# A change to a kernel

A Trainium2 kernel in raw Bass. Each change is traced through the code before it is run; then its result is given, and at the end why.

## The inputs

From the reference program:

~~~python
kernel_name = 'mk_gnn_preln_d4_gnn_r8_60ff62'
~~~

The reference program's inputs, by name, type and shape:

~~~text
x: float32 [6250, 160]
src: int32 [100000]
dst: int32 [100000]
edge_attr_10: float32 [100000, 10]
edge_attr_16: float32 [100000, 16]
edge_attr_3: float32 [100000, 3]
edge_attr_4: float32 [100000, 4]
edge_attr_64: float32 [100000, 64]
edge_attr_8: float32 [100000, 8]
node_vec1: float32 [6250, 1]
node_vec1_n2: float32 [6250, 1]
node_vec1_n3: float32 [6250, 1]
L0_gnn_Wfc1: float32 [16, 64]
L0_gnn_Wfc2: float32 [64, 192]
L0_gnn_Wsc0: float32 [64, 64]
L0_gnn_Wsc1: float32 [32, 32]
L0_gnn_Wl1_0: float32 [64, 64]
L0_gnn_Wl1_1: float32 [32, 32]
L0_gnn_Wl2_s: float32 [96, 64]
L0_gnn_Wl2_v: float32 [96, 32]
L0_gnn_Wa: float32 [96, 1]
L1_gnn_Ws_sc_a: float32 [64, 64]
L1_gnn_Wv_sc_a: float32 [32, 32]
L1_gnn_Ws_sc_c: float32 [64, 64]
L1_gnn_Wv_sc_c: float32 [32, 32]
L1_gnn_Ws_l1_a: float32 [64, 64]
L1_gnn_Wv_l1_a: float32 [32, 32]
L1_gnn_Ws_l1_c: float32 [64, 64]
L1_gnn_Wv_l1_c: float32 [32, 32]
L1_gnn_W_fc1: float32 [10, 100]
L1_gnn_W_fc2: float32 [100, 192]
L1_gnn_Ws_l2_a: float32 [96, 96]
L1_gnn_Wv_l2_a: float32 [96, 96]
L1_gnn_Ws_l2_c: float32 [96, 96]
L1_gnn_Wv_l2_c: float32 [96, 96]
L1_gnn_Ws_l3: float32 [96, 64]
L1_gnn_Wv_l3: float32 [96, 32]
L2_gnn_W_skip0: float32 [64, 96]
L2_gnn_W_skip1: float32 [32, 32]
L2_gnn_W_nl0: float32 [64, 64]
L2_gnn_W_nl1: float32 [32, 32]
L2_gnn_W_fc1: float32 [64, 64]
L2_gnn_W_fc2: float32 [64, 224]
L2_gnn_W_out_s: float32 [96, 96]
L2_gnn_W_out_v: float32 [128, 32]
L3_gnn_Wsc0: float32 [64, 64]
L3_gnn_Wsc1: float32 [32, 32]
L3_gnn_Wl1_0: float32 [64, 64]
L3_gnn_Wl1_1: float32 [32, 32]
L3_gnn_Wfc1: float32 [8, 64]
L3_gnn_Wfc2: float32 [64, 64]
L3_gnn_Wfc3: float32 [64, 192]
L3_gnn_Wl2_s: float32 [96, 64]
L3_gnn_Wl2_v: float32 [96, 32]
L3_gnn_Wa: float32 [96, 1]
~~~

## The kernel

This version passes the check below. Parts that the changes do not touch are left out, as marked.

~~~python
from contextlib import ExitStack
import concourse.bass as bass
from concourse import mybir
ALU = mybir.AluOpType
ACT = mybir.ActivationFunctionType
F32 = mybir.dt.float32
I32 = mybir.dt.int32
I16 = mybir.dt.int16
AX_X = mybir.AxisListType.X
N, E, D = 6250, 100000, 160
S, V = 64, 32
P = 128
NT = -(-N // P)
NREST = N - (NT - 1) * P
EM = 780
EC = EM + 4
REST = P * EM
NLAST = E - REST - P
# ... lines 19 to 25 stand in the diff
OFF_BUCKET = 64 * P
HC = 4
RING = 4
ROUNDS = EC // (RING * HC)
# ... lines 30 to 33 left out
SLOT_OPS = 11
ROW_D = dict(w=40, a16=0, a10=16, a8=26, sh=34, dl=38, idx=39)
ROW_S = dict(w=71, a64=0, sh=64, dl=69, idx=70)
LAYERS = [
    dict(aw=385, xw=450, col=ROW_D["a16"], by_act=1, wn=192, rows=ROW_D, nout=161),
    dict(aw=384, xw=450, col=ROW_D["a10"], by_act=1, wn=192, rows=ROW_D, nout=320),
    dict(aw=480, xw=544, col=ROW_S["a64"], by_act=3, wn=224, rows=ROW_S, nout=192),
    dict(aw=384, xw=450, col=ROW_D["a8"], by_act=2, wn=192, rows=ROW_D, nout=161),
]
VM0, COUNT, CROSS = 96, 384, 384
PAIR_STEP = ROW_D["w"]
PAIR_ROWS = PAIR_STEP + ROW_D["sh"]
NC_IDENT, NC_TRI, NC_IOTA, NC_ONES, NC_BUCKET, NC_STEP = 0, 128, 256, 384, 512, 512 + NT
STEPC = -(-PAIRS // P)
# ... lines 48 to 58 left out
def gnn_kernel(nc, A, out):
    with ExitStack() as ctx:
        sem = lambda name: ctx.enter_context(nc.semaphore(name))
        rows_d = nc.dram_tensor("rows_by_dst", (SLOTS, ROW_D["w"]), F32).ap()
        rows_s = nc.dram_tensor("rows_by_src", (SLOTS, ROW_S["w"]), F32).ap()
        table = nc.dram_tensor("node_table", (NT * P, D), F32).ap()
# ... lines 65 to 68 left out
        top = [0]
        def cut(*shape):
            n = 1
            for s in shape:
                n *= s
            off = top[0]
            top[0] += n
            assert top[0] <= TOTAL, (top[0], TOTAL)
            v = arena[:, off:off + n]
            if len(shape) == 2:
                v = v.rearrange("p (a b) -> p a b", b=shape[1])
            elif len(shape) == 3:
                v = v.rearrange("p (a b c) -> p a b c", b=shape[1], c=shape[2])
            elif len(shape) == 4:
                v = v.rearrange("p (a b c d) -> p a b c d", b=shape[1], c=shape[2], d=shape[3])
            return v
        const = cut(NCONST)
        ident = const[:, NC_IDENT:NC_IDENT + P]
        tri = const[:, NC_TRI:NC_TRI + P]
        iota = const[:, NC_IOTA:NC_IOTA + P]
# ... lines 89 to 116 left out
        assert sort_top <= layer_base + NT * LAYERS[0]["aw"]
        top[0] = work_base
        vec_sq, vec_norm = cut(EC, 3), cut(3, EC)
        top[0] = work_base
        part_x = cut((NT + 1) // 2 * D)
        assert top[0] <= work_top
        PAY_W = ROW_S["w"] + 1
        keep = EC * 8 + RING * HC * PAY_W
        top[0] = TOTAL - keep
        KEPT = top[0]
        tail = cut(EC, 8)
        pay_s = [cut(HC, PAY_W) for _ in range(RING)]
        B = []
        for L, c in enumerate(LAYERS):
            top[0] = layer_base
            b = {}
            b["agg_off"] = top[0]
            b["agg"] = cut(NT, c["aw"])
            b["w1"] = {0: lambda: cut(128), 1: lambda: cut(2, 100), 2: lambda: cut(64), 3: lambda: cut(128)}[L]()
            b["w2"] = cut(c["wn"] if L == 1 else 2 * c["wn"])
            if L == 3:
                b["wmid"] = cut(128)
            b["ps"] = cut(256 if L == 1 else 160)
            b["pv"] = cut(384 if L == 1 else 192)
            b["oa"] = cut(c["nout"])
            b["om"] = cut(3, c["nout"])
            if L == 2:
# ... lines 144 to 163 stand in the diff
            b["hTv"] = [cut(P) for _ in range(2)]
            b["u"] = [cut(352) for _ in range(2)]
            b["utmp"] = [cut(320) for _ in range(2)]
            b["sk"] = [cut(192) for _ in range(2)]
            b["scal"] = [cut(8) for _ in range(2)]
            top[0] = rings
            b["_pad"] = cut(2 * D + 4 * P + 2 * 352 + 2 * 320 + 2 * 192 + 16)
            b["aggS"] = [cut(c["aw"]) for _ in range(2)]
            if L == 2:
                b["aTA"] = [cut(P) for _ in range(2)]
            b["aTB"] = [cut(4, P) for _ in range(2)]
# ... lines 175 to 180 stand in the diff
                assert top[0] <= KEPT
                top[0] = rings + 2 * D + 4 * P + 2 * 352 + 2 * 320 + 2 * 192 + 16
                st16, st10, st8, st4 = ([cut(CC, w) for _ in range(2)] for w in (16, 10, 8, 4))
                pay_d = [cut(CC, ROW_D["w"]) for _ in range(2)]
                adr = [cut(CC).bitcast(I32) for _ in range(2)]
                pay_rest = cut(2, ROW_D["w"])
                assert top[0] <= rings + 8000
            B.append(b)
        B[2]["ws"] = arena[:, B[2]["agg_off"] + 20000:B[2]["agg_off"] + 21280].rearrange("p (a b) -> p a b", b=640)
        bank = ctx.enter_context(nc.psum_tensor("bank", [P, 8, 512], F32))
# ... lines 191 to 196 stand in the diff
        x_in = sem("x_in")
        weights_in = sem("weights_in")
        prefilled_d, prefilled_s = sem("prefilled_d"), sem("prefilled_s")
# ... lines 200 to 216 left out
        rows_in = [sem(f"rows_in{i}") for i in range(4)]
        gath_in = [sem(f"gath_in{i}") for i in range(4)]
        prod_free = sem("prod_free")
        turned, turned_sb, hidden1, hidden1_sb, hidden2, hidden_sb = (
            sem(n) for n in ("turned", "turned_sb", "hidden1", "hidden1_sb", "hidden2", "hidden_sb"))
        e_scaled, dot_step = sem("e_scaled"), sem("dot_step")
        w_ready, first_products, copies_done, x_ready = sem("w_ready"), sem("first_products"), sem("copies_done"), sem("x_ready")
# ... lines 224 to 247 left out
        def weight_loads(L):
# ... lines 249 to 301 left out
            if L == 3:
                for g in range(2):
                    at = PAIR_STEP * g + c["col"]
                    r.append((b["w1"][at:at + 8, 64 * g:64 * g + 64], A["L3_gnn_Wfc1"]))
                    r.append((b["wmid"][64 * g:64 * g + 64, 64 * g:64 * g + 64], A["L3_gnn_Wfc2"]))
# ... lines 307 to 320 left out
        tile_at = lambda t: bass.ds(X0 + t * D, D)
        x_tile = lambda t: arena[:, tile_at(t)]
        def agg_tile(L, t):
            return arena[:, bass.ds(B[L]["agg_off"] + t * LAYERS[L]["aw"], LAYERS[L]["aw"])]
        def out_count(upto, s):
            tiles = NT - NT // 2 if s == 0 else NT // 2
            return sum(16 * tiles * (2 if L == 2 else 1) for L in range(upto))
# ... lines 328 to 334 stand in the diff
        mask_off = sq_off + NT
        ln_rstd_off = mask_off + 2 * NT + 3 * NT
        ln_bias_off = ln_rstd_off + NT
        def arena_col(off, t):
            return arena[:, off + t:off + t + 1] if isinstance(t, int) else arena[:, bass.ds(t + off, 1)]
        @block.sync
        def _(sp):
# ... lines 342 to 352 left out
            for name, at, w in (("edge_attr_16", ROW_D["a16"], 16), ("edge_attr_10", ROW_D["a10"], 10),
                                ("edge_attr_8", ROW_D["a8"], 8), ("edge_attr_4", ROW_D["sh"], 4)):
                sp.dma_start(pay_rest[:, 0, at:at + w], A[name][REST:REST + P, :]).then_inc(rest_in, 16)
                sp.dma_start(pay_rest[0:NLAST, 1, at:at + w], A[name][REST + P:E, :]).then_inc(rest_in, 16)
            def prefill(rows, w, landed):
                per = SLOTS * w // P
                whole = per // 2048
                flat = rows.rearrange("(p r) w -> p (r w)", p=P)
# ... lines 361 to 386 left out
            def load_payload(r, s):
                if not (isinstance(r, int) and r == 0):
                    sp.wait_ge(sent[s], r * (16 * HC))
                last = isinstance(r, int) and r == ROUNDS - 1 and s == RING - 1
                col = r * (RING * HC) + HC * s
# ... lines 392 to 397 left out
                sp.dma_start(pay_s[s][:, :, 64:PAY_W], tail[:, bass.ds(col, HC), :]).then_inc(payload_in[s], 16)
# ... lines 399 to 402 left out
            for L, c in enumerate(LAYERS):
# ... lines 404 to 415 left out
                def store(t, s, k):
                    sp.wait_ge(u_ready, k + 2)
                    sp.dma_start(table[bass.ds(t * P, P), :], b["u"][s][:, 0:D]).then_inc(table_out[s], 16)
                    if L == 2:
                        sp.dma_start(skip_dram[bass.ds(t * P, P), :], b["u"][s][:, 160:352]).then_inc(table_out[s], 16)
# ... lines 421 to 443 left out
                if L == 0:
                    sp.wait_ge(prefilled_s, 16 * -(-(SLOTS * ROW_S["w"] // P) // 2048))
                stage(sp, stage_of(L, 2))
                R = rows_s if L == 2 else rows_d
                w = c["rows"]["w"]
                per_quad = R.rearrange("(q p u) w -> p q (u w)", p=P, u=4)
                def load(q, s, k):
                    sp.wait_ge(x_ready, k)
                    sp.wait_ge(copies_done, k)
                    sp.dma_start(b["rows"][s].rearrange("p a b -> p (a b)"), per_quad[:, q, :] if isinstance(q, int) else
# ... lines 454 to 460 stand in the diff
                if moving:
                    load_iteration(0, first_round(L, "edges"))
                    with sp.Fori(1, moving) as i:
# ... lines 464 to 471 stand in the diff
                if L == 2:
                    def fetch(t, s, k):
                        if k is not None:
                            sp.wait_ge(o_y, k)
                        sp.dma_start(b["sk"][s], skip_dram[bass.ds(t * P, P), :]).then_inc(skip_in[s], 16)
# ... lines 477 to 488 left out
        def _(pool):
# ... lines 490 to 492 left out
            def scatter_rows(i, s):
                pool.wait_ge(payload_ready, i * 2 + (s + 1))
                pool.sem_inc(pool_steps, 1)
                for j in range(CC):
                    pool.indirect_dma_start(
                        out=rows_d, out_offset=bass.IndirectOffsetOnAxis(ap=adr[s][:, j:j + 1], axis=0),
                        in_=pay_d[s][:, j, :], in_offset=None).then_inc(scattered[s], 16)
            def scatter_rest():
                pool.wait_ge(rest_in, 16 * 8)
                pool.sem_inc(pool_steps, 1)
                pool.wait_ge(rest_ready, 1)
                pool.sem_inc(pool_steps, 1)
                for j, n in ((0, P), (1, NLAST)):
                    pool.indirect_dma_start(
                        out=rows_d, out_offset=bass.IndirectOffsetOnAxis(ap=addr_d[0:n, EM + j:EM + j + 1], axis=0),
                        in_=pay_rest[0:n, j, :], in_offset=None).then_inc(rest_scattered, 16)
            def send(s, j, r):
                last = isinstance(r, int) and r == ROUNDS - 1 and s == RING - 1
                if last and j > 1:
                    return
                n = (P, NLAST)[j] if last else P
                if j == 0:
                    pool.wait_ge(payload_in[s], r * 32 + (48 if last else 32))
                    pool.sem_inc(pool_steps, 1)
                w = ROW_S["w"]
                pool.indirect_dma_start(
                    out=rows_s, out_offset=bass.IndirectOffsetOnAxis(ap=pay_s[s].bitcast(I32)[0:n, j, w:w + 1], axis=0),
                    in_=pay_s[s][0:n, j, 0:w], in_offset=None).then_inc(sent[s], 16)
            def send_rounds(first, n):
# ... lines 522 to 526 left out
                for r in range(first + whole, first + n):
                    for s in range(RING):
                        for j in range(HC):
                            send(s, j, r)
            for L, c in enumerate(LAYERS):
                b = B[L]
                first = [b["w1"], b["w2"]] + ([b["wmid"]] if L == 3 else []) + [b["ws"], b["pv"], b["oa"], b["om"]] + ([b["oc"]] if L == 2 else [])
                for k, v in enumerate(first):
                    ins = pool.memset(v, 0.0)
                    if k == len(first) - 1:
                        ins.then_inc(agg_zero, 1)
                if L == 0:
                    pool.wait_ge(prefilled_d, 16 * -(-(SLOTS * ROW_D["w"] // P) // 2048))
                    pool.sem_inc(pool_steps, 1)
# ... lines 541 to 547 left out
                else:
# ... lines 549 to 552 left out
                    if L < 3:
                        send_rounds(first_round(L, "pre"), IN_PRE[L - 1])
                    if L == 2:
# ... lines 556 to 586 stand in the diff
                if L == 2:
                    def take(t, s, k):
                        pool.wait_ge(agg_T, k)
# ... lines 590 to 596 left out
        def _(act):
            act.wait_ge(const_in, 16)
            def load_chunk(k, s):
                for name, st in (("edge_attr_16", st16), ("edge_attr_10", st10), ("edge_attr_8", st8), ("edge_attr_4", st4)):
                    w = A[name].shape[1]
                    act.dma_start(st[s].rearrange("p c w -> p (c w)"),
                                  A[name][0:REST, :].rearrange("(p c) w -> p (c w)", c=EM)[:, bass.ds(k * (CC * w), CC * w)]).then_inc(stage_in[s], 16)
            def fill(i, s, more=True):
                k = i * 2 + s
                cols = bass.ds(k * CC, CC)
# ... lines 607 to 618 left out
                act.activation(pay_[:, :, r["sh"]:r["sh"] + 4], st4[s], ACT.Copy).then_inc(payload_ready, 1)
# ... lines 620 to 631 left out
            for L, c in enumerate(LAYERS):
# ... lines 633 to 645 left out
                act.activation(ln_rstd, ln_sq, ACT.Sqrt, bias=eps, scale=1.0 / D).then_inc(ln_b, 1)
# ... lines 647 to 650 left out
                def normed(t, s, k):
                    act.wait_ge(hT_ready, k)
                    act.activation(b["h"][s], x_tile(t), ACT.Relu, bias=arena_col(ln_bias_off, t),
                                   scale=arena_col(ln_rstd_off, t)).then_inc(h_ready, 1)
                def second(t, s, k):
                    act.wait_ge(f_ready, k)
                    act.activation(b["utmp"][s], bank[:, f_bank(L, s) + 1, 0:320], ACT.Copy, scale=arena_col(nv_off + NT, t)).then_inc(f_tmp, 1)
                NB = NT * L
                if L == 0:
                    r = ROW_D
                    act.wait_ge(slot_step[0], SLOT_OPS * (CHUNKS + 1) + 1)
                    act.activation(pay_rest[:, :, r["idx"]:r["idx"] + 1].bitcast(I32), idx_s[:, EM:EM + 2].rearrange("p (c o) -> p c o", o=1), ACT.Copy)
                    act.activation(pay_rest[:, :, r["dl"]:r["dl"] + 1], low_d[:, EM:EM + 2].rearrange("p (c o) -> p c o", o=1), ACT.Copy).then_inc(rest_ready, 1)
# ... lines 664 to 682 left out
                if L == 1:
                    for t in range(NT - 3, NT):
                        second(t, t % 2, NB + t + 1)
# ... lines 686 to 752 stand in the diff
                    act.activation(b["aggS"][s], agg_tile(L, t), ACT.Copy, scale=arena_col(recip_off, t) if L == 0 else 1.0).then_inc(agg_st, 1)
                def after(t, s, k):
                    if L == 1:
                        act.wait_ge(o_ready, k)
                        act.activation(b["utmp"][s][:, 0:160], bank[:, 4 + s, 160:320], ACT.Copy, scale=arena_col(mask_off + NT, t)).then_inc(o_tmp, 1)
# ... lines 758 to 780 left out
        def _(pe):
            pe.sem_inc(hT_ready, 2)
            pe.sem_inc(agg_T, 2)
# ... lines 784 to 789 left out
            for L, c in enumerate(LAYERS):
# ... lines 791 to 803 left out
                def turn_h(s, k):
                    pe.wait_ge(h_ready, k)
                    pe.transpose(bank[0:96, s, P:2 * P], b["h"][s][:, 64:160], ident)
                    pe.transpose(bank[0:64, s, 0:P], b["h"][s][:, 0:64], ident).then_inc(hT_ready, 1)
                def mix(s, k, kfree):
# ... lines 809 to 812 left out
                    both = lambda bk, half, o, n: bank[:, bk, 0:2 * half].rearrange("p (z w) -> p z w", z=2)[:, :, o:o + n]
# ... lines 814 to 827 left out
                    for s in range(2):
                        turn_h(1 - s, i * 2 + (NB + s + 2))
                        mix(s, i * 2 + (NB + s + 1), i * 2 + (NB + s + 1))
# ... lines 831 to 908 stand in the diff
                    a = b["aggS"][s]
                    if L == 2:
                        pe.transpose(bank[0:96, 2 * s, 0:P], a[:, CROSS:CROSS + 96], ident)
                    for v in range(4):
                        ins = pe.transpose(bank[0:96, 2 * s + 1, P * v:P * (v + 1)], a[:, 96 * v:96 * v + 96], ident)
# ... lines 914 to 940 left out
        @block.vector
        def _(dve):
            step = Count(dve_step)
# ... lines 944 to 951 stand in the diff
            dve.sem_inc(node_x, 2)
            dve.memset(idx_d[:, EM:ES], OFF_BUCKET).then_inc(off_set, 1)
            dve.memset(idx_s[:, EM:ES], OFF_BUCKET).then_inc(off_set, 1)
# ... lines 955 to 960 left out
            bval = lambda k: const[:, bass.ds(NC_BUCKET + k, 1)]
            scan_flat = scan_keep.rearrange("p k c -> p (k c)")
            for o, (idx, addr, low, landed) in enumerate(((idx_d, addr_d, low_d, idx_in), (idx_s, addr_s, low_s, idx_s_in))):
# ... lines 964 to 967 left out
                then(dve.tensor_scalar(low, itmp[1], 1.0, None, ALU.add))
# ... lines 969 to 971 left out
                def count(k, buf):
                    dve.tensor_scalar(buf[:, 0:EC], bucket[:, 0:EC], bval(k), 0.0, ALU.is_equal, ALU.add,
                                      accum_out=totals[:, bass.ds(k, 1)]).then_inc(dve_step, 1)
# ... lines 975 to 999 left out
                dve.sem_inc(done, 1)
                def chunk_slots(k, s):
                    cols, at = bass.ds(k * CC, CC), lambda n: k * SLOT_OPS + n + 1
# ... lines 1003 to 1008 left out
                    dve.tensor_tensor(hot[:, :, 1:CC + 1], bucket[:, cols].unsqueeze(1).to_broadcast([P, NT, CC]),
                                      bucket_p.unsqueeze(2).to_broadcast([P, NT, CC]), ALU.is_equal).then_inc(done, 1)
                    dve.wait_ge(done, at(2))
                    dve.tensor_tensor_scan(run.rearrange("p k c -> p (k c)"), scan_flat, hot.rearrange("p k c -> p (k c)"), 0.0,
                                           ALU.mult, ALU.add).then_inc(done, 1)
                    dve.wait_ge(done, at(3))
                    dve.tensor_tensor(own, hot[:, :, 1:CC + 1], run[:, :, 1:CC + 1], ALU.mult).then_inc(done, 1)
                    dve.wait_ge(done, at(4))
                    dve.tensor_reduce(slot_f, own.rearrange("p k c -> p c k"), AX_X, ALU.add).then_inc(done, 1)
# ... lines 1018 to 1038 left out
            dve.tensor_reduce(vec_norm[:, 0, :], vec_sq, AX_X, ALU.add).then_inc(vec_summed, 1)
# ... lines 1040 to 1051 left out
            half = (NT + 1) // 2
# ... lines 1053 to 1060 left out
            for L, c in enumerate(LAYERS):
                b = B[L]
                xw, wn = c["xw"], c["wn"]
# ... lines 1064 to 1067 left out
                if L:
                    sq3d = arena[:, b["agg_off"]:b["agg_off"] + NT * D].rearrange("p (t d) -> p t d", d=D)
                    means()
                    dve.tensor_tensor(sq3d, x, mean_of(0, NT), ALU.add).then_inc(ln_a, 1)
# ... lines 1072 to 1124 left out
                if L:
                    dve.wait_ge(ln_b, 2 * L)
                    dve.tensor_reduce(ln_sq, sq3d, AX_X, ALU.add).then_inc(ln_a, 1)
# ... lines 1128 to 1139 left out
                def finish(t, s, k, kout, ks):
                    dve.wait_ge(f_ready, k)
                    if kout is not None:
                        dve.wait_ge(table_out[s], kout)
                    u, f = b["u"][s], bank[:, f_bank(L, s), :]
                    if L == 1:
                        dve.wait_ge(f_tmp, ks)
                        dve.scalar_tensor_tensor(out=u[:, 0:320], in0=f[:, 0:320], scalar=arena_col(nv_off, t), in1=b["utmp"][s],
                                                 op0=ALU.mult, op1=ALU.add).then_inc(u_ready, 1)
                    elif L == 2:
                        dve.tensor_copy(u[:, 0:352], f[:, 0:352]).then_inc(u_ready, 1)
                    else:
                        dve.tensor_scalar(u[:, 0:320], f[:, 0:320], arena_col(nv_off, t), None, ALU.mult).then_inc(u_ready, 1)
                    if L != 2:
                        dve.wait_ge(u_ready, k + 2)
                        dve.tensor_tensor(x_tile(t), x_tile(t), u[:, 160:320], ALU.add)
# ... lines 1156 to 1160 left out
                with dve.Fori(0, NT // 2 - 1) as i:
                    for s in range(2):
                        evacuate(1 - s, i * 2 + (NB + s + 4))
# ... lines 1164 to 1191 stand in the diff
                    if L == 2:
# ... lines 1193 to 1230 stand in the diff
                if L == 0:
                    counts = b["agg"][:, :, COUNT]
                    then(dve.tensor_scalar(recip_count, counts, 1.0, None, ALU.max))
# ... lines 1234 to 1240 left out
                def result(t, s, k, ks, kk, k_skip):
# ... lines 1242 to 1244 left out
                    if L in (0, 3):
                        sc = b["scal"][s][:, 0:1]
                        dve.tensor_scalar(sc, o[:, 0:1], arena_col(sq_off, t), None, ALU.mult).then_inc(dve_step, 1)
                        dve.wait_ge(dve_step, ks)
                        dve.scalar_tensor_tensor(out=xt, in0=o[:, 1:161], scalar=sc, in1=xt, op0=ALU.mult, op1=ALU.add).then_inc(node_x, 1)
                    if L == 1:
                        dve.wait_ge(o_tmp, kk)
                        dve.scalar_tensor_tensor(out=u[:, 0:160], in0=o[:, 0:160], scalar=arena_col(mask_off, t), in1=b["utmp"][s][:, 0:160],
                                                 op0=ALU.mult, op1=ALU.add).then_inc(dve_step, 1)
                        dve.wait_ge(dve_step, ks)
                        dve.tensor_tensor(xt, xt, u[:, 0:160], ALU.add).then_inc(node_x, 1)
                    if L == 2:
                        dve.wait_ge(skip_in[s], k_skip)
                        dve.tensor_tensor(u[:, 0:192], o[:, 0:192], b["sk"][s], ALU.add).then_inc(o_y, 1)
# ... lines 1259 to 1261 left out
                        dve.tensor_tensor(u[:, 256:352].rearrange("p (v m) -> p v m", m=3), u[:, 96:192].rearrange("p (v m) -> p v m", m=3),
                                          gt[:, 64:96].unsqueeze(2).to_broadcast([P, 32, 3]), ALU.mult).then_inc(dve_step, 1)
                        dve.wait_ge(dve_step, ks)
                        dve.tensor_tensor(xt, xt, u[:, 192:352], ALU.add).then_inc(node_x, 1)
# ... lines 1266 to 1290 left out
~~~

## The check

Each version is built for the chip and then run in the instruction-level simulator with its race detector on. The run must end, and the outputs must be finite and agree with the reference within bounds. A version can fail by a data race, a semaphore race, a deadlock, NaN or inf, wrong values, a read of memory that it has not written, or a refusal by the build. The simulator fills memory that was never written with NaN and refuses most reads of bytes that still belong to an earlier tile. The race detector takes semaphore waits and drains, with what follows from them, as order. Queue order serves between TensorE's matmuls and transposes, except in the row-tile case below; on another engine it does not order a compute instruction's write after an earlier compute instruction's read, whatever the distance. It also counts as data races, when nothing orders them, two engines on one PSUM bank and 32-partition quadrant, reads included; two matmuls from different row tiles of one tiling mode into one bank and quadrant; and two Pool instructions in which different Q7 cores both read or both write the same 16 partitions, the cores being counted from each operand's start partition. A wait on an engine's compute instruction covers its earlier compute instructions. Most reads of SBUF or PSUM bytes last written under another tensor's name are refused, padding included.

## Change 1, to the kernel above

~~~diff
--- before.py
+++ after.py
@@ -19,7 +19,7 @@
 PAIRS = -(-((E + NT * 255) // 256) // 8) * 8
 QUADS = PAIRS // 2
 ITERS = PAIRS // 8
-SLOTS = (QUADS + 2) * 512
+SLOTS = (QUADS + 3) * 512
 CC = 30
 CHUNKS = EM // CC
 ES = (CHUNKS + 1) * CC
@@ -144,20 +144,21 @@
                 b["oc"] = cut(c["nout"])
             rings = top[0]
             b["rows"] = [cut(4, c["rows"]["w"]) for _ in range(4)]
-            b["gath"] = [cut(2, D) for _ in range(4)]
-            b["X"] = [cut(2, c["xw"]) for _ in range(2)]
-            b["S"] = [cut(2, P) for _ in range(2)]
-            b["esh"] = [cut(2, 3, V) for _ in range(2)]
-            b["dot"] = [cut(2, V) for _ in range(2)]
+            b["gath"] = [cut(4, D) for _ in range(4)]
+            b["X"] = [cut(4, c["xw"]) for _ in range(2)]
+            b["S"] = [cut(4, P) for _ in range(2)]
+            b["esh"] = [cut(4, 3, V) for _ in range(2)]
+            b["dot"] = [cut(4, V) for _ in range(2)]
             if L == 2:
-                b["cA"], b["cB"] = ([cut(2, 3, V) for _ in range(4)] for _ in range(2))
-                b["cC"] = [cut(2, 3, V) for _ in range(2)]
+                b["cA"], b["cB"] = ([cut(4, 3, V) for _ in range(2)] for _ in range(2))
+                b["cC"] = [cut(4, 3, V) for _ in range(2)]
             else:
-                b["E0"] = [cut(2, D) for _ in range(4)]
+                b["E0"] = [cut(4, D) for _ in range(2)]
             b["tT"] = [cut(4 if L == 2 else 2, P) for _ in range(2)]
             b["hT"] = [cut(4 if L == 1 else 2, P) for _ in range(2)]
             if L == 3:
                 b["h1T"] = [cut(2, P) for _ in range(2)]
+            rings_end = top[0]
             top[0] = rings
             b["h"] = [cut(D) for _ in range(2)]
             b["hTs"] = [cut(P) for _ in range(2)]
@@ -175,6 +176,7 @@
             if L in (0, 1, 3):
                 top[0] = max(top[0], rings + 8000)
             b["ws"] = cut(2, 640) if L != 2 else None
+            top[0] = max(top[0], rings_end)
             assert L > 1 or top[0] <= KEPT
             if L == 0:
                 addr_d, low_d, idx_s = cut(ES).bitcast(I32), cut(ES), cut(ES).bitcast(I32)
@@ -191,6 +193,12 @@
         onehot_p = bank[:, 2:5, :].rearrange("p a b -> p (a b)")[:, 0:NT * (CC + 1)].rearrange("p (k c) -> p k c", c=CC + 1)
         bucket_p = bank[:, 5, 0:NT]
         f_bank = lambda L, s: 6 + s if L == 0 else 4 + 2 * s
+        def w_bank(s):
+            return bank[:, 2 + 2 * s:4 + 2 * s, :].rearrange("p g (v w) -> p v g w", v=2)
+        def turn_bank(u, n=1):
+            return bank[:, 0, P * u:P * (u + n)]
+        def hidden_bank(u, n=1):
+            return bank[:, 1, P * u:P * (u + n)]
         stage_end, front_end = sem("stage_end"), sem("front_end")
         const_in = sem("const_in")
         idx_in, idx_s_in, off_set, zero_set = sem("idx_in"), sem("idx_s_in"), sem("off_set"), sem("zero_set")
@@ -328,7 +336,7 @@
         def rows_base(L, q):
             return L * (ITERS + (1 if q < 2 else 0))
         def gath_base(L, s):
-            return L * (2 * ITERS + (1 if s == 0 else 0))
+            return L * (ITERS + (1 if s == 0 else 0))
         nv_off = X0 + NT * D
         recip_off = nv_off + 3 * NT
         sq_off = recip_off + NT
@@ -454,7 +462,7 @@
                                  per_quad[:, bass.ds(q, 1), :].rearrange("p a b -> p (a b)")).then_inc(rows_in[s], 16)
                 def load_iteration(i, r):
                     for s in range(4):
-                        load(i * 4 + s, s, i * 8 + ((PAIRS + 1) * L + 2 * s + 2))
+                        load(i * 4 + s, s, i * 4 + ((QUADS + 1) * L + s + 1))
                         if r is not None:
                             load_payload(r, s)
                 moving = IN_EDGES[L] if L < 2 else 0
@@ -464,8 +472,8 @@
                         load_iteration(i, i + first_round(L, "edges"))
                 with sp.Fori(moving, ITERS) as i:
                     load_iteration(i, None)
-                for s in range(2):
-                    load(QUADS + s, s, (PAIRS + 1) * L + 2 * (QUADS + s) + 2)
+                for s in range(3 if L == 3 else 2):
+                    load(QUADS + s, s, (QUADS + 1) * L + QUADS + s + 1)
                 stage(sp, stage_of(L, 3))
                 if L < 2:
                     load_rounds(first_round(L, "post"), IN_POST[L])
@@ -556,31 +564,29 @@
                         for s in range(RING):
                             pool.wait_ge(sent[s], 16 * HC * ROUNDS - (16 * (HC - 2) if s == RING - 1 else 0))
                 stage(pool, stage_of(L, 2))
-                def gather(rs, q, s, k_rows, k_free):
-                    pool.wait_ge(rows_in[q], k_rows)
+                def gather(s, k_rows, k_free, r):
+                    pool.wait_ge(rows_in[s], k_rows)
                     pool.sem_inc(pool_steps, 1)
                     pool.wait_ge(prod_free, k_free)
                     pool.sem_inc(pool_steps, 1)
-                    for g in range(2):
-                        u = 2 * (rs % 2) + g
+                    for u in range(4):
                         col = c["rows"]["idx"]
                         pool.indirect_dma_start(
-                            out=b["gath"][s][:, g, :], out_offset=None, in_=table,
-                            in_offset=bass.IndirectOffsetOnAxis(ap=b["rows"][q].bitcast(I32)[:, u, col:col + 1], axis=0),
+                            out=b["gath"][s][:, u, :], out_offset=None, in_=table,
+                            in_offset=bass.IndirectOffsetOnAxis(ap=b["rows"][s].bitcast(I32)[:, u, col:col + 1], axis=0),
                         ).then_inc(gath_in[s], 16)
+                        if r is not None:
+                            send(s, u, r)
                 def gather_iteration(i, r):
-                    for k in range(8):
-                        gather(k, k // 2, k % 4, i * 16 + 16 * (rows_base(L, k // 2) + 1), i * 8 + ((PAIRS + 1) * L + k + 1))
-                        if r is not None:
-                            for j in range(HC // 2):
-                                send(k // 2, HC // 2 * (k % 2) + j, r)
+                    for s in range(4):
+                        gather(s, i * 16 + 16 * (rows_base(L, s) + 1), i * 4 + ((QUADS + 1) * L + s + 1), r)
                 moving = IN_EDGES[L] if L < 2 else 0
                 if moving:
                     with pool.Fori(0, moving) as i:
                         gather_iteration(i, i + first_round(L, "edges"))
                 with pool.Fori(moving, ITERS) as i:
                     gather_iteration(i, None)
-                gather(0, 0, 0, 16 * (rows_base(L, 0) + ITERS + 1), (PAIRS + 1) * L + PAIRS + 1)
+                gather(0, 16 * (rows_base(L, 0) + ITERS + 1), (QUADS + 1) * L + QUADS + 1, None)
                 stage(pool, stage_of(L, 3))
                 if L < 2:
                     send_rounds(first_round(L, "post"), IN_POST[L])
@@ -686,67 +692,73 @@
                 stage(act, stage_of(L, 2))
                 def act_turn(par, kt):
                     act.wait_ge(turned, kt)
-                    rowsn, cols = (ROW_S["w"], 512) if L == 2 else (PAIR_ROWS, 256)
-                    act.activation(b["tT"][par][0:rowsn, :, :], bank[0:rowsn, 0, 0:cols].rearrange("p (a b) -> p a b", b=P),
-                                   ACT.Copy).then_inc(turned_sb, 1)
+                    tT = b["tT"][par]
+                    if L == 2:
+                        act.activation(tT[0:ROW_S["w"], :, :], turn_bank(0, 4)[0:ROW_S["w"], :].rearrange("p (a b) -> p a b", b=P), ACT.Copy).then_inc(turned_sb, 1)
+                    else:
+                        act.activation(tT[0:PAIR_ROWS, :, :], turn_bank(0, 2)[0:PAIR_ROWS, :].rearrange("p (a b) -> p a b", b=P),
+                                       ACT.Copy).then_inc(turned_sb, 1)
                 def act_hidden(par, kh):
                     act.wait_ge(hidden1, kh)
+                    first = hidden_bank(0, 2).rearrange("p (a b) -> p a b", b=P)
                     if L == 0:
-                        act.activation(b["hT"][par], bank[:, 1, 0:256].rearrange("p (a b) -> p a b", b=P), ACT.Silu, scale=0.25).then_inc(hidden_sb, 1)
+                        act.activation(b["hT"][par], first, ACT.Silu, scale=0.25).then_inc(hidden_sb, 1)
                     elif L == 1:
-                        act.activation(b["hT"][par][0:100, :, :], bank[0:100, 1, :].rearrange("p (a b) -> p a b", b=P), ACT.Silu).then_inc(hidden_sb, 1)
+                        act.activation(b["hT"][par][0:100, :, :], hidden_bank(0, 4)[0:100, :].rearrange("p (a b) -> p a b", b=P), ACT.Silu).then_inc(hidden_sb, 1)
                     elif L == 2:
-                        act.activation(b["hT"][par], bank[:, 1, 0:256].rearrange("p (a b) -> p a b", b=P), ACT.Relu).then_inc(hidden_sb, 1)
+                        act.activation(b["hT"][par], first, ACT.Relu).then_inc(hidden_sb, 1)
                     else:
-                        act.activation(b["h1T"][par], bank[:, 1, 0:256].rearrange("p (a b) -> p a b", b=P), ACT.Gelu_apprx_tanh,
-                                       scale=8.0 ** -0.5).then_inc(hidden1_sb, 1)
+                        act.activation(b["h1T"][par], first, ACT.Gelu_apprx_tanh, scale=8.0 ** -0.5).then_inc(hidden1_sb, 1)
                 def act_hidden2(par, kh):
                     act.wait_ge(hidden2, kh)
-                    act.activation(b["hT"][par], bank[:, 1, 256:512].rearrange("p (a b) -> p a b", b=P), ACT.Gelu_apprx_tanh,
+                    act.activation(b["hT"][par], hidden_bank(2, 2).rearrange("p (a b) -> p a b", b=P), ACT.Gelu_apprx_tanh,
                                    scale=0.125).then_inc(hidden_sb, 1)
-                def act_scale(n, i):
-                    gs, q = n % 4, (n // 2) % 4
-                    act.wait_ge(gath_in[gs], i * 64 + 32 * (gath_base(L, gs) + 1 + n // 4))
+                def act_scale(q, i, k_free):
+                    s, gs = q % 2, q % 4
+                    act.wait_ge(gath_in[gs], i * 64 + 64 * (gath_base(L, gs) + 1 + q // 4))
+                    act.wait_ge(prod_free, k_free)
                     sh = c["rows"]["sh"]
-                    for g in range(2):
-                        G = b["gath"][gs][:, g, :]
-                        col = lambda m: b["rows"][q][:, 2 * (n % 2) + g, sh + m:sh + m + 1]
+                    for u in range(4):
+                        G = b["gath"][gs][:, u, :]
+                        col = lambda m: b["rows"][gs][:, u, sh + m:sh + m + 1]
                         if L == 2:
-                            act.activation(b["cA"][gs][:, g, 2, :], G[:, 64:96], ACT.Copy, scale=col(1))
-                            ins = act.activation(b["cB"][gs][:, g, 0, :], G[:, 128:160], ACT.Copy, scale=col(1))
+                            act.activation(b["cA"][s][:, u, 2, :], G[:, 64:96], ACT.Copy, scale=col(1))
+                            ins = act.activation(b["cB"][s][:, u, 0, :], G[:, 128:160], ACT.Copy, scale=col(1))
                         else:
-                            ins = act.activation(b["E0"][gs][:, g, :], G, ACT.Copy, scale=col(0))
+                            ins = act.activation(b["E0"][s][:, u, :], G, ACT.Copy, scale=col(0))
                     ins.then_inc(e_scaled, 1)
                 by_act = c["by_act"]
-                def act_last(n, kp):
-                    act.wait_ge(first_products, kp)
-                    s, q = n % 2, (n // 2) % 4
-                    for g in range(2):
+                def act_last(q, k):
+                    act.wait_ge(first_products, k)
+                    for u in range(4):
                         for m in range(3 - by_act, 3):
                             sh = c["rows"]["sh"] + m + (0 if L == 2 else 1)
                             v = VM0 + 96 * m
-                            ins = act.activation(b["X"][s][:, g, v:v + 64], b["X"][s][:, g, c["xw"] - 64:c["xw"]], ACT.Copy,
-                                                 scale=b["rows"][q][:, 2 * (n % 2) + g, sh:sh + 1])
+                            ins = act.activation(b["X"][q % 2][:, u, v:v + 64], b["X"][q % 2][:, u, c["xw"] - 64:c["xw"]], ACT.Copy,
+                                                 scale=b["rows"][q][:, u, sh:sh + 1])
                     ins.then_inc(copies_done, 1)
-                QB, PB = (QUADS + 2) * L, (PAIRS + 1) * L
+                QB, PB = (QUADS + 2) * L, (QUADS + 1) * L
                 act_turn(0, QB + 1)
                 act_turn(1, QB + 2)
                 act_hidden(0, QB + 1)
                 if L == 3:
                     act_hidden2(0, 1)
                 act_hidden(1, QB + 2)
-                act_scale(0, 0)
+                if L == 3:
+                    act_turn(0, QB + 3)
+                    act_hidden2(1, 2)
+                    act_hidden(0, QB + 3)
+                act_scale(0, 0, PB + 3)
+                ahead = 3 if L == 3 else 2
                 with act.Fori(0, ITERS) as i:
                     for q in range(4):
-                        act_last(2 * q, i * 8 + (PB + 2 * q + 1))
-                        act_scale(2 * q + 1, i)
-                        act_turn(q % 2, i * 4 + (QB + q + 3))
+                        act_last(q, i * 4 + (PB + q + 1))
+                        act_turn((q + ahead) % 2, i * 4 + (QB + q + ahead + 1))
+                        act_scale(q + 1, i, i * 4 + (PB + q + 4))
                         if L == 3:
-                            act_hidden2((q + 1) % 2, i * 4 + (q + 2))
-                        act_last(2 * q + 1, i * 8 + (PB + 2 * q + 2))
-                        act_scale(2 * q + 2, i)
-                        act_hidden(q % 2, i * 4 + (QB + q + 3))
-                act_last(0, PB + PAIRS + 1)
+                            act_hidden2(q % 2, i * 4 + (q + 3))
+                        act_hidden((q + ahead) % 2, i * 4 + (QB + q + ahead + 1))
+                act_last(0, PB + QUADS + 1)
                 stage(act, stage_of(L, 3))
                 def take(t, s, k):
                     act.wait_ge(agg_T, k)
@@ -831,78 +843,90 @@
                 mix(0, NB + NT, NB + NT)
                 stage(pe, stage_of(L, 2))
                 wn = c["wn"]
-                QB, PB = (QUADS + 2) * L, (PAIRS + 1) * L
-                def turn(q, par, k_rows, k_bank):
+                QB, PB = (QUADS + 2) * L, (QUADS + 1) * L
+                def turn(q, k_rows, k_bank):
                     pe.wait_ge(rows_in[q], k_rows)
                     if k_bank is not None:
                         pe.wait_ge(turned_sb, k_bank)
                     rows = b["rows"][q]
                     if L == 2:
                         for u in range(4):
-                            ins = pe.transpose(bank[0:ROW_S["w"], 0, P * u:P * u + P], rows[:, u, :], ident)
+                            ins = pe.transpose(turn_bank(u)[0:ROW_S["w"], :], rows[:, u, :], ident)
                     else:
                         flat = rows.rearrange("p a b -> p (a b)")
                         for v in range(2):
-                            ins = pe.transpose(bank[0:PAIR_ROWS, 0, P * v:P * v + P],
+                            ins = pe.transpose(turn_bank(v)[0:PAIR_ROWS, :],
                                                flat[:, 2 * PAIR_STEP * v:2 * PAIR_STEP * v + PAIR_ROWS], ident)
                     ins.then_inc(turned, 1)
                 def first_layer(par, k_turned, k_bank):
                     pe.wait_ge(turned_sb, k_turned)
                     if k_bank is not None:
-                        pe.wait_ge(hidden_sb, k_bank)
+                        pe.wait_ge(hidden1_sb if L == 3 else hidden_sb, k_bank)
                     tT = b["tT"][par]
                     if L == 2:
                         for g in range(2):
-                            ins = pe.matmul(bank[64 * g:64 * g + 64, 1, 0:256], b["w1"][0:ROW_S["w"], :],
+                            ins = pe.matmul(hidden_bank(0, 2)[64 * g:64 * g + 64, :], b["w1"][0:ROW_S["w"], :],
                                             tT[0:ROW_S["w"], g:4:2, :], start=True, stop=True, tile_position=(0, 64 * g))
                     elif L == 1:
                         for u in range(4):
-                            ins = pe.matmul(bank[0:100, 1, P * u:P * u + P], b["w1"][0:PAIR_ROWS, u % 2, :],
+                            ins = pe.matmul(hidden_bank(u)[0:100, :], b["w1"][0:PAIR_ROWS, u % 2, :],
                                             tT[0:PAIR_ROWS, u // 2, :], start=True, stop=True)
                     else:
-                        ins = pe.matmul(bank[:, 1, 0:256], b["w1"][0:PAIR_ROWS, :], tT[0:PAIR_ROWS, :, :], start=True, stop=True)
+                        ins = pe.matmul(hidden_bank(0, 2), b["w1"][0:PAIR_ROWS, :], tT[0:PAIR_ROWS, :, :], start=True, stop=True)
                     ins.then_inc(hidden1, 1)
-                def second_layer(par, k):
+                def second_layer(par, k, k_bank):
                     pe.wait_ge(hidden1_sb, k)
+                    if k_bank is not None:
+                        pe.wait_ge(hidden_sb, k_bank)
                     for v in range(2):
-                        ins = pe.matmul(bank[:, 1, 256 + P * v:256 + P * v + P], b["wmid"], b["h1T"][par][:, v, :], start=True, stop=True)
+                        ins = pe.matmul(hidden_bank(2 + v), b["wmid"], b["h1T"][par][:, v, :], start=True, stop=True)
                     ins.then_inc(hidden2, 1)
-                def edge_weights(rp, par, s, k_hidden, k_free):
+                def edge_weights(par, k_hidden, k_free):
                     pe.wait_ge(hidden_sb, k_hidden)
                     pe.wait_ge(prod_free, k_free)
-                    if L == 1:
+                    for v in range(2):
                         for g in range(2):
-                            ins = pe.matmul(bank[:, 2 + s, wn * g:wn * g + wn], b["hT"][par][0:100, 2 * rp + g, :], b["w2"][0:100, :],
-                                            start=True, stop=True)
-                    else:
-                        ins = pe.matmul(bank[:, 2 + s, 0:2 * wn], b["hT"][par][:, rp, :], b["w2"], start=True, stop=True)
+                            W = w_bank(par)[:, v, g, 0:wn]
+                            if L == 1:
+                                ins = pe.matmul(W, b["hT"][par][0:100, 2 * v + g, :], b["w2"][0:100, :], start=True, stop=True)
+                            else:
+                                half = slice(64 * g, 64 * g + 64)
+                                ins = pe.matmul(W, b["hT"][par][half, v, :], b["w2"][half, wn * g:wn * g + wn],
+                                                start=True, stop=True, tile_position=(64 * g, 0))
                     ins.then_inc(w_ready, 1)
-                def sums(s, k_x, k_free):
-                    pe.wait_ge(x_ready, k_x + 8)
-                    pe.wait_ge(copies_done, k_x + 8)
+                def sums(s, j, k_x, k_free):
+                    pe.wait_ge(x_ready, k_x)
+                    pe.wait_ge(copies_done, k_x)
                     pe.wait_ge(summed, k_free)
                     X, Sx = b["X"][s], b["S"][s]
                     for g in range(2):
-                        ins = pe.matmul(bank[:, 4 + 2 * s, 0:c["aw"]], Sx[:, g, :], X[:, g, 0:c["aw"]], start=g == 0, stop=g == 1)
+                        ins = pe.matmul(bank[:, 6 + j, 0:c["aw"]], Sx[:, 2 * j + g, :], X[:, 2 * j + g, 0:c["aw"]], start=g == 0, stop=g == 1)
                     ins.then_inc(sums_ready, 1)
-                turn(0, 0, 16 * (rows_base(L, 0) + 1), QB if L else None)
-                turn(1, 1, 16 * (rows_base(L, 1) + 1), QB + 1)
-                first_layer(0, QB + 1, QB if L else None)
+                def rows_count(q):
+                    return 16 * (rows_base(L, q % 4) + 1 + q // 4)
+                turn(0, rows_count(0), QB if L else None)
+                turn(1, rows_count(1), QB + 1)
+                first_layer(0, QB + 1, (QB if 0 < L < 3 else None))
                 if L == 3:
-                    second_layer(0, 1)
-                first_layer(1, QB + 2, QB + 1)
-                edge_weights(0, 0, 0, QB + 1, PB + 3)
+                    second_layer(0, 1, None)
+                    first_layer(1, QB + 2, 1)
+                    turn(2, rows_count(2), QB + 2)
+                    edge_weights(0, QB + 1, PB + 3)
+                    second_layer(1, 2, QB + 1)
+                    first_layer(0, QB + 3, 2)
+                else:
+                    first_layer(1, QB + 2, QB + 1)
+                    edge_weights(0, QB + 1, PB + 3)
+                ahead = 3 if L == 3 else 2
                 with pe.Fori(0, ITERS) as i:
                     for q in range(4):
-                        nq = (q + 2) % 4
-                        turn(nq, q % 2, i * 16 + 16 * (rows_base(L, nq) + (1 if q < 2 else 2)), i * 4 + (QB + q + 2))
+                        edge_weights((q + 1) % 2, i * 4 + (QB + q + 2), i * 4 + (PB + q + 4))
+                        turn((q + ahead) % 4, i * 16 + rows_count(q + ahead), i * 4 + (QB + q + ahead))
+                        sums(q % 2, 0, i * 4 + (PB + q + 5), i * 8 + (PAIRS * L + 2 * q + 1))
                         if L == 3:
-                            second_layer((q + 1) % 2, i * 4 + (q + 2))
-                        edge_weights(1, q % 2, 1, i * 4 + (QB + q + 1), i * 8 + (PB + 2 * q + 4))
-                        sums(0, i * 8 + (PB + 2 * q + 1), i * 8 + (PAIRS * L + 2 * q + 1))
-                        first_layer(q % 2, i * 4 + (QB + q + 3), i * 4 + (QB + q + 2))
-                        edge_weights(0, (q + 1) % 2, 0, i * 4 + (QB + q + 2), i * 8 + (PB + 2 * q + 5))
-                        sums(1, i * 8 + (PB + 2 * q + 2), i * 8 + (PAIRS * L + 2 * q + 2))
+                            second_layer(q % 2, i * 4 + (q + 3), i * 4 + (QB + q + 2))
+                        first_layer((q + ahead) % 2, i * 4 + (QB + q + ahead + 1), i * 4 + ((0 if L == 3 else QB) + q + ahead))
+                        sums(q % 2, 1, i * 4 + (PB + q + 5), i * 8 + (PAIRS * L + 2 * q + 2))
                 stage(pe, stage_of(L, 3))
                 def turn_sums(s, k):
                     pe.wait_ge(agg_st, k)
@@ -944,8 +968,8 @@
             def then(ins):
                 step.up(ins)
                 dve.wait_ge(dve_step, step.n)
-            dve.sem_inc(x_ready, 8)
-            dve.sem_inc(copies_done, 8)
+            dve.sem_inc(x_ready, 4)
+            dve.sem_inc(copies_done, 4)
             dve.sem_inc(prod_free, 4)
             dve.sem_inc(summed, 2)
             dve.sem_inc(u_ready, 2)
@@ -1164,28 +1188,30 @@
                         finish(i * 2 + (s + 2), s, i * 2 + (NB + s + 3), i * per + (out_count(L, s) + per), i * 2 + (s + 3))
                 finish(NT - 1, 0, NB + NT, out_count(L, 0) + per * (NT // 2), NT)
                 stage(dve, stage_of(L, 2))
-                QB, PB = (QUADS + 2) * L, (PAIRS + 1) * L
+                PB = (QUADS + 1) * L
                 rw = c["rows"]
-                def products(rp, q, gs, s, k_gath, k):
+                def products(gs, k_gath, k):
                     dve.wait_ge(gath_in[gs], k_gath)
+                    s = gs % 2
                     X, G, esh, dot = b["X"][s], b["gath"][gs], b["esh"][s], b["dot"][s]
-                    E0 = G if L == 2 else b["E0"][gs]
-                    W = bank[:, 2 + s, 0:2 * wn].rearrange("p (g w) -> p g w", w=wn)
-                    rows, onehot = b["rows"][q][:, 2 * rp:2 * rp + 2, :], b["S"][s]
+                    E0 = G if L == 2 else b["E0"][s]
+                    W = w_bank(s)
+                    rows, onehot = b["rows"][gs], b["S"][s]
                     sh1 = rw["sh"] + (0 if L == 2 else 1)
-                    sh = lambda m, n, w: rows[:, :, sh1 + m:sh1 + m + n].unsqueeze(3).to_broadcast([P, 2, n, w])
+                    sh = lambda m, n, w: rows[:, :, sh1 + m:sh1 + m + n].unsqueeze(3).to_broadcast([P, 4, n, w])
                     by_m = lambda a: a.rearrange("p g (m v) -> p g m v", m=3)
-                    w_m = lambda o: W[:, :, o:o + V].unsqueeze(2).to_broadcast([P, 2, 3, V])
+                    split = lambda a: a.rearrange("p (v g) w -> p v g w", g=2)
+                    w_m = lambda v, o: W[:, v, :, o:o + V].unsqueeze(2).to_broadcast([P, 2, 3, V])
                     e1 = by_m(G[:, :, 64:160])
                     ins = dve.tensor_tensor(esh, e1, sh(0, 3, V), ALU.mult)
                     if L == 2:
-                        cA, cB = b["cA"][gs], b["cB"][gs]
+                        cA, cB = b["cA"][s], b["cB"][s]
                         dve.tensor_tensor(cA[:, :, 0:2, :], e1[:, :, 1:3, :], sh(2, 2, V), ALU.mult)
                         ins = dve.tensor_tensor(cB[:, :, 1:3, :], e1[:, :, 0:2, :], sh(2, 2, V), ALU.mult)
                     ins.then_inc(dot_step, 1)
                     dve.wait_ge(w_ready, k)
                     w1e0 = X[:, :, xw - 64:xw]
-                    dve.tensor_tensor(w1e0, W[:, :, 64:128], G[:, :, 0:64], ALU.mult).then_inc(first_products, 1)
+                    dve.tensor_tensor(split(w1e0), W[:, :, :, 64:128], split(G[:, :, 0:64]), ALU.mult).then_inc(first_products, 1)
                     dve.wait_ge(dot_step, k * 2 - 1)
                     ins = dve.tensor_reduce(dot, esh.rearrange("p g m v -> p g v m"), AX_X, ALU.add)
                     dve.wait_ge(e_scaled, k)
@@ -1193,38 +1219,43 @@
                         ins = dve.tensor_tensor(b["cC"][s], cA, cB, ALU.subtract)
                     ins.then_inc(dot_step, 1)
                     Xv = by_m(X[:, :, VM0:VM0 + 288])
-                    dve.tensor_tensor(X[:, :, 0:64], W[:, :, 0:64], E0[:, :, 0:64], ALU.mult)
-                    dve.tensor_tensor(Xv[:, :, :, 64:96], w_m(128), by_m(E0[:, :, 64:160]), ALU.mult)
+                    dve.tensor_tensor(split(X[:, :, 0:64]), W[:, :, :, 0:64], split(E0[:, :, 0:64]), ALU.mult)
+                    for v in range(2):
+                        two = slice(2 * v, 2 * v + 2)
+                        dve.tensor_tensor(Xv[:, two, :, 64:96], w_m(v, 128), by_m(E0[:, two, 64:160]), ALU.mult)
                     dve.wait_ge(dot_step, k * 2)
-                    ins = dve.tensor_tensor(X[:, :, 64:96], W[:, :, 160:192], dot, ALU.mult)
-                    if L == 2:
-                        ins = dve.tensor_tensor(by_m(X[:, :, CROSS:CROSS + 96]), w_m(192), b["cC"][s], ALU.mult)
+                    ins = dve.tensor_tensor(split(X[:, :, 64:96]), W[:, :, :, 160:192], split(dot), ALU.mult)
+                    if L == 2:
+                        for v in range(2):
+                            two = slice(2 * v, 2 * v + 2)
+                            ins = dve.tensor_tensor(by_m(X[:, two, CROSS:CROSS + 96]), w_m(v, 192), b["cC"][s][:, two, :, :], ALU.mult)
                     ins.then_inc(prod_free, 1)
-                    ins = dve.tensor_tensor(onehot, iota.unsqueeze(1).to_broadcast([P, 2, P]),
-                                            rows[:, :, rw["dl"]:rw["dl"] + 1].to_broadcast([P, 2, P]), ALU.is_equal)
+                    ins = dve.tensor_tensor(onehot, iota.unsqueeze(1).to_broadcast([P, 4, P]),
+                                            rows[:, :, rw["dl"]:rw["dl"] + 1].to_broadcast([P, 4, P]), ALU.is_equal)
                     if c["by_act"] < 3:
                         n = 3 - c["by_act"]
                         dve.wait_ge(first_products, k)
-                        ins = dve.tensor_tensor(Xv[:, :, 0:n, 0:64], w1e0.unsqueeze(2).to_broadcast([P, 2, n, 64]), sh(0, n, 64), ALU.mult)
+                        ins = dve.tensor_tensor(Xv[:, :, 0:n, 0:64], w1e0.unsqueeze(2).to_broadcast([P, 4, n, 64]), sh(0, n, 64), ALU.mult)
                     ins.then_inc(x_ready, 1)
                 def add(s, tile, k_sums, k_prev):
                     dve.wait_ge(sums_ready, k_sums)
                     dve.wait_ge(summed, k_prev)
                     a = agg_tile(L, tile)
-                    sm = bank[:, 4 + 2 * s, 0:c["aw"]]
+                    sm = bank[:, 6 + s, 0:c["aw"]]
                     dve.tensor_tensor(a, a, sm, ALU.add).then_inc(summed, 1)
                 brow = bucket_rows[1 if L == 2 else 0]
                 def iteration(i):
-                    for r in range(8):
-                        n = r + 1
-                        products(n % 2, (n // 2) % 4, n % 4, n % 2,
-                                 i * 64 + 32 * (gath_base(L, n % 4) + 1 + n // 4), i * 8 + (PB + n + 1))
-                        tile = dve.value_load(brow[0:1, bass.ds(i * 8 + r, 1)], min_val=0, max_val=NT - 1)
-                        add(r % 2, tile, i * 8 + (PAIRS * L + r + 1), i * 8 + (PAIRS * L + r + 2))
+                    for q in range(4):
+                        n = q + 1
+                        products(n % 4, i * 64 + 64 * (gath_base(L, n % 4) + 1 + n // 4), i * 4 + (PB + n + 1))
+                        for j in range(2):
+                            r = 2 * q + j
+                            tile = dve.value_load(brow[0:1, bass.ds(i * 8 + r, 1)], min_val=0, max_val=NT - 1)
+                            add(j, tile, i * 8 + (PAIRS * L + r + 1), i * 8 + (PAIRS * L + r + 2))
                 if L == 0:
                     for s in range(2):
                         dve.memset(b["X"][s][:, :, COUNT:COUNT + 1], 1.0)
-                products(0, 0, 0, 0, 32 * (gath_base(L, 0) + 1), PB + 1)
+                products(0, 64 * (gath_base(L, 0) + 1), PB + 1)
                 with dve.Fori(0, ITERS) as i:
                     iteration(i)
                 stage(dve, stage_of(L, 3))
~~~

### Trace

1. The diff, in order:
- `SLOTS` goes from `(QUADS + 2) * 512` to `(QUADS + 3) * 512`.
- `gath`, `X`, `S`, `esh`, `dot` and `cC` become four wide; `cA`, `cB` and `E0` go from 4 to 2 deep; `rings_end` raises `top[0]`.
- `w_bank` (banks 2-5), `turn_bank` (bank 0) and `hidden_bank` (bank 1) are new.
- `gath_base`, `load` and the trailing loads (3 for L 3) are recounted per quad.
- Pool `gather` takes a quad with four indirect DMAs.
- ACT: `act_scale` waits on `prod_free`; `act_last` is per quad; L 3 looks ahead 3.
- PE: `first_layer` at L 3 waits on `hidden1_sb`; `second_layer` gets `k_bank`; `edge_weights` uses row tiles; `sums` uses banks 6 and 7.
- DVE: seeds 8 become 4; `products` and `iteration` go per quad.

2. Counts. `PAIRS` = ceil(112495/256) rounded up to a multiple of 8 = 440, so `QUADS` = 220 and `ITERS` = 55. A layer runs `products` 1 + 4*55 = 221 = `QUADS + 1` times, which matches `PB`. The seeds are 4. Load of quad 4 waits for `x_ready` ≥ PB+5, which is quad 0 done; last trip, quad 219 waits for PB+220, which is quad 215 done. Gather has the same offsets on `prod_free`. `rows_in` for L 3 adds quads 220, 221 and 222, and L 3 is the last layer, so `rows_base` stays right. Quad 222 ends at row 223*512 = `SLOTS`, in bounds.

3. Do the two-deep `E0`, `X` and W lose a guard? W bank pair (q+1)%2 was last read by quad q-1; `edge_weights` waits for `prod_free` ≥ PB+q+4 = seed 4 plus q products, so quad q-1 has released it. `act_scale` uses the same count for `E0`. `X` of quad q-1 is rewritten by quad q+1 after the adds of quad q-1 in the preceding trip, and those waited on `sums_ready`. These uses are ordered.

4. Do the row tiles collide? `tile_position=(64 * g, 0)` writes `w_bank(par)[:, v, g, 0:wn]`. In "p g (v w) -> p v g w", g is the bank and v the 256-word half, so row tile 0 goes to bank 2+2s and row tile 1 to bank 3+2s. They never share a bank, and wn = 224 at most fits 256. Both matmuls in a bank use start and stop with no open accumulation, so clearing `has_written` harms nothing.

5. `sums`: pair r uses bank 6+j and waits for `summed` ≥ PAIRS*L+r+1; seed 2 plus r-1 adds means pair r-2 is out of the bank. The `x_ready` wait PB+q+5 is quad q itself. Closed.

6. DVE operands: `split(...)` and the W views have three free dims; each instruction has one PSUM input. `dot` is read after `dot_step` ≥ 2k. Legal as printed.

7. Space. L 0 rings: 640+2560+3600+1024+1536+512+1280+512+512 = 12176 words, and L 2's grow from 11504 to 17264. `TOTAL` and the earlier cuts are left out, so the sum cannot be formed. For L 0 `ws` now sits inside the grown rings at rings+8000; the printed L 2 `ws` already lies inside `agg`, which fits use only before the edge stage. Its reads are in left-out lines.

8. Bank 0. Does `turn` overwrite while ACT reads? L 0 trip q waits for `turned_sb` ≥ QB+q+2, all earlier turns copied. L 3 waits for QB+q+3, with three turns issued before. Ordered.

9. Bank 1, L 0 to 2. `first_layer` for quad q+2 waits for `hidden_sb` ≥ QB+q+2, so the only ACT reader of bank 1, `act_hidden`, has finished. Ordered.

10. Bank 1, L 3. Here there are two readers: `act_hidden` reads columns 0:256 and increments `hidden1_sb`; `act_hidden2` reads columns 256:512 and increments `hidden_sb`. `first_layer` now executes `pe.wait_ge(hidden1_sb if L == 3 else hidden_sb, k_bank)`. Does anything still hold `first_layer` behind `act_hidden2`?

11. Prologue. PE issues `second_layer(0, 1, None)`, whose `hidden2` increment to 1 frees `act_hidden2(0, 1)`. PE then issues `first_layer(1, QB + 2, 1)`. Its waits are `turned_sb` ≥ QB+2 and `hidden1_sb` ≥ 1. ACT's order is turn 0, turn 1, `act_hidden(0, QB + 1)`, `act_hidden2(0, 1)`. Both waits are met by instructions before `act_hidden2`; the second was already needed by `second_layer`. So PE writes bank 1 columns 0:256 on all 128 partitions while ACT reads bank 1 columns 256:512, with no wait between.

12. The loop, trip q = 0. `second_layer(0, 3, QB+2)` raises `hidden2` to 3; `first_layer(1, QB+4, 3)` follows. `hidden1_sb` ≥ 3 is already met, and `turned_sb` QB+4 comes from `act_turn`, which stands before `act_hidden2(0, 3)` on ACT. The read that raises `hidden_sb` to QB+3 is not waited for until the next trip's `edge_weights`. The pattern repeats on middle and last trips. The columns are disjoint, but the Trainium skill's PSUM page states that two engines in one bank and 32-partition quadrant collide whichever columns they touch, reads included.

13. Could this be closed by the old form? The removed line waited for `hidden_sb` ≥ QB+q+2 after `second_layer` number q+2, exactly the `act_hidden2` read. That wait left with the change. `edge_weights` waits on `hidden_sb`, but only after the prologue's `first_layer(1, ...)`, too late for it.

14. Does anything stop earlier? The L 3 prologue has no cycle: turn 2 needs `turned_sb` QB+2, `edge_weights(0)` needs `hidden_sb` QB+1, `second_layer(1)` needs `hidden1_sb` 2, each produced by ACT without a later PE step. Pool's `send` order per round is still s, then u from 0 to 3, after its payload wait.

15. Weighing: the unordered PE write and ACT read on bank 1 at L 3 stand on every quad, prologue included. A space refusal cannot be shown from the printed lines, and the remaining counts agree. The forecast is a data race through a PSUM bank conflict.

Verdict before the run: it fails with a data race (chance of passing: 5 in 100).

### Result

The version failed with a data race.

~~~text
PsumBankConflict: PSUM bank conflict (core 0): Activation READ(bank) and the earlier PE WRITE(bank) both use PSUM bank 1, partitions 0-31, and nothing orders them: the earlier instruction is PE instruction #10847 and engine Activation is only synchronized with PE instructions through #10846.
Prior Instruction I-5678 :  PE Matmult wait:S[hidden1_sb]>=1 out=[dt.float32@bank_set+512:[[4096, 128], [1, 256]]] in=[dt.float32@arena_set+40342:[[51900, 74], [1, 256]], dt.float32@arena_set+28322:[[51900, 74], [1, 128]]] start_tensor_calc=True stop_tensor_calc=True tile_size=(128, 128) tile_position=(0, 0)  update:S[hidden1]++1
Current Instruction I-4601 : ACT Activation wait:S[hidden2]>=1 out=[dt.float32@arena_set+40598:[[51900, 128], [1, 256]]] in=[dt.float32@bank_set+768:[[4096, 128], [1, 256]], 0, 0.125, 0] func=ActivationFunctionType.Gelu_apprx_tanh  update:S[hidden_sb]++1
~~~

## Trying a fix

Step 11 found this pair: PE #10847 is the prologue's `first_layer(1, QB + 2, 1)`, writing bank 1 from word 512 behind `hidden1_sb` ≥ 1, and the ACT read from word 768 is `act_hidden2(0, 1)`. Step 12 found its loop twin, step 13 the lost wait.

~~~diff
--- before.py
+++ after.py
@@ -862,5 +862,5 @@
                     pe.wait_ge(turned_sb, k_turned)
                     if k_bank is not None:
-                        pe.wait_ge(hidden1_sb if L == 3 else hidden_sb, k_bank)
+                        pe.wait_ge(hidden_sb, k_bank)
                     tT = b["tT"][par]
                     if L == 2:
@@ -910,9 +910,9 @@
                 if L == 3:
                     second_layer(0, 1, None)
-                    first_layer(1, QB + 2, 1)
+                    first_layer(1, QB + 2, QB + 1)
                     turn(2, rows_count(2), QB + 2)
                     edge_weights(0, QB + 1, PB + 3)
                     second_layer(1, 2, QB + 1)
-                    first_layer(0, QB + 3, 2)
+                    first_layer(0, QB + 3, QB + 2)
                 else:
                     first_layer(1, QB + 2, QB + 1)
@@ -926,5 +926,5 @@
                         if L == 3:
                             second_layer(q % 2, i * 4 + (q + 3), i * 4 + (QB + q + 2))
-                        first_layer((q + ahead) % 2, i * 4 + (QB + q + ahead + 1), i * 4 + ((0 if L == 3 else QB) + q + ahead))
+                        first_layer((q + ahead) % 2, i * 4 + (QB + q + ahead + 1), i * 4 + (QB + q + ahead))
                         sums(q % 2, 1, i * 4 + (PB + q + 5), i * 8 + (PAIRS * L + 2 * q + 2))
                 stage(pe, stage_of(L, 3))
~~~

At L 3 each `first_layer` now waits for the `act_hidden2` of the quad before it: QB+1, QB+2, then QB+q+3. That read needs only `second_layer`, `turn` and `edge_weights` steps already issued, and `act_scale` needs products of quad q, so no cycle appears. The wait for `hidden1_sb` remains in `second_layer`. L 0 to 2 keep their counts, and nothing moves in memory. The remaining risk is a later fault in L 3 or in left-out lines. Chance of passing: 87 in 100.

The patched version passed the check.

The run confirms in the simulator, not on a chip, that the build, the counts and layer 3's values hold. The patch cures the fault. The loop hunk was not tested alone. It gives up the overlap of a quad's first layer with the previous quad's second Gelu; the three-quad look-ahead stays. "Each `first_layer`" is false: `first_layer(0, QB + 1, ...)` gets `None` at L 3. "Needs only" is false too: in the loop `act_last(q, ...)` also stands before `act_hidden2` on ACT and waits for quad q's first product. "`act_scale` needs products of quad q" is false as well: its `prod_free` ≥ PB+q+4 less the seed of 4 is q products, so it needs quad q-1's. Both rest on PE steps issued before trip q's `first_layer`, so the absence of a cycle stands.

## Why change 1 failed

The rule, in the message and the Trainium skill's PSUM page, is that two engines must not share a bank and quadrant unordered, even at disjoint columns. Before change 1 the prologue's second `first_layer` waited for `hidden_sb` ≥ QB+1, which is `act_hidden2`'s increment. If the accesses overlap, that page says a chip raises `PSUM_COLLISION` and a colliding read mostly gets wrong data; not run on a chip.

The trace in hindsight. Steps 10 and 11 decided it. Step 2 is false in "ceil(112495/256)": the code floors, giving 439, and rounding up to a multiple of 8 still yields 440. Step 7's sums are false too: they take `V` as 64, but the code has `S, V = 64, 32`, so L 0's rings are 11152 words (`esh` 768, `dot` 256) and L 2's grow from 9072 to 13936; `ws` at rings+8000 still falls inside L 0's. The in-loop races of step 12 follow from the same code, but the failing run stopped in the prologue, so it did not show them. That run got through the build, which settles step 7's doubt about space as far as refusal goes; the reads of `ws` there rested on left-out lines, and the patched version keeps that layout and passes.

To carry over. When a wait moves to an earlier semaphore, list every access by another engine to the PSUM bank and quadrants about to be written, at other columns too, and check that the waits that remain still order each of them with the write.
